# A change to a kernel

A Trainium2 kernel in Tile for eight cores. Each change is traced through the code before it is run; then its result is given, and at the end why.

## The inputs

From the reference program:

~~~python
kernel_name = 'mk_xattn_ffn_d1_seqx_r8_830582'
~~~

The reference program's inputs, by name, type and shape, before any split over the cores:

~~~text
x: bfloat16 [128, 64, 128]
ctx_1024: bfloat16 [128, 64, 128]
L0_xattn_Wq: bfloat16 [128, 128]
L0_xattn_bq: bfloat16 [128]
L0_xattn_Wk: bfloat16 [128, 128]
L0_xattn_bk: bfloat16 [128]
L0_xattn_Wv: bfloat16 [128, 128]
L0_xattn_bv: bfloat16 [128]
L0_xattn_Wo: bfloat16 [128, 128]
L0_xattn_bo: bfloat16 [128]
L0_ffn_weight: bfloat16 [128, 128]
L0_ffn_bias: bfloat16 [128]
L0_ffn_so_conv_w: bfloat16 [32, 4]
L0_ffn_so_conv_b: bfloat16 [32]
L0_ffn_so_gamma: bfloat16 [32]
L0_ffn_so_beta: bfloat16 [32]
L0_ffn_so_lin_w: bfloat16 [128, 32]
L0_ffn_so_lin_b: bfloat16 [128]
L0_ffn_si_conv_w: bfloat16 [32, 4]
L0_ffn_si_conv_b: bfloat16 [32]
L0_ffn_si_gamma: bfloat16 [32]
L0_ffn_si_beta: bfloat16 [32]
L0_ffn_si_lin_w: bfloat16 [128, 32]
L0_ffn_si_lin_b: bfloat16 [128]
~~~

## The kernel

This version passes the check below.

~~~python
import ml_dtypes
import numpy as np
from concourse import mybir
F32 = mybir.dt.float32
BF16 = mybir.dt.bfloat16
ACTF = mybir.ActivationFunctionType
ALU = mybir.AluOpType
AX = mybir.AxisListType
EPS = 1e-5
NEG = -3.0e38
SAFE = 1.0e30
LNEXP = "natural_log_exp_and_others"
def input_shard_spec():
    return {
        "x": (("core_a", "core_b", "hbm"), None, None),
        "ctx_1024": (("core_a", "core_b", "hbm"), None, None),
    }
def _const_bf16():
    ident = np.eye(128, dtype=np.float32)
    ones_row = np.zeros((128, 128), np.float32)
    ones_row[0] = 1.0
    return np.concatenate([ident, ones_row], axis=1).astype(ml_dtypes.bfloat16)
def _const_f32():
    d = np.arange(128)
    mq = ((d[:, None] // 8) % 4 == np.arange(4)[None, :]).astype(np.float32)
    mb = (d[:, None] // 64 == np.arange(2)[None, :]).astype(np.float32)
    mbr = ((d[:, None] // 32) % 2 == np.arange(2)[None, :]).astype(np.float32)
    m4 = (d[:, None] // 4 == np.arange(32)[None, :]).astype(np.float32)
    return np.concatenate([mq, mb, mbr, m4], axis=1)
def _const_late():
    d = np.arange(128)
    fold = (d[:, None] % 64 == d[None, :] % 64).astype(np.float32) / 16.0
    ident = np.eye(128, dtype=np.float32)
    one = np.ones((128, 128), np.float32)
    epsr = np.tile(np.array([[0.0, EPS / 8.0]], np.float32), (128, 8))
    return np.concatenate([fold, ident, one, epsr], axis=1)
def kernel(tc, ins, outs):
    nc = tc.nc
    x, ctx, out = ins["x"], ins["ctx_1024"], outs[0]
    groups = [list(range(8))]
    d_cb = nc.inline_tensor(_const_bf16(), name="d_cb")
    d_cf = nc.inline_tensor(_const_f32(), name="d_cf")
    d_cl = nc.inline_tensor(_const_late(), name="d_cl")
    PE = nc.tensor
    isq = 1.0 / float(np.sqrt(np.float32(8.0)))
    def row(n):
        return ins[n].rearrange("(o d) -> o d", o=1)
    with (
        tc.sbuf_pool(name="w", bufs=1) as wp,
        tc.sbuf_pool(name="big", bufs=1) as bp,
        tc.sbuf_pool(name="work", bufs=3) as kp,
        tc.psum_pool(name="ps", bufs=2) as pp,
    ):
        x_sb = bp.tile([128, 4, 2, 128], BF16, name="x_sb")
        c_sb = bp.tile([128, 8, 128], BF16, name="c_sb")
        cb = wp.tile([128, 256], BF16, name="cb")
        cf = wp.tile([128, 40], F32, name="cf")
        cl = wp.tile([128, 400], F32, name="cl")
        wq = [wp.tile([128, 128], BF16, name="w_" + n) for n in "qkvo"]
        wff = wp.tile([128, 128], BF16, name="wff")
        lin = wp.tile([128, 2, 2, 32], BF16, name="lin")
        rowsA = wp.tile([3, 128], BF16, name="rowsA")
        rowsB = wp.tile([4, 128], BF16, name="rowsB")
        biasb = wp.tile([128, 128], BF16, name="biasb")
        lrow = wp.tile([1, 512], BF16, name="lrow")
        every = wp.tile([128, 8, 2], F32, name="every")
        gath = bp.tile([128, 2, 8, 256], BF16, name="gath")
        gath3 = bp.tile([64, 4, 8, 256], BF16, name="gath3")
        xv = x.rearrange("(G b) (p tt) d -> G (b p) tt d", G=4, tt=2).rearrange("G p tt d -> p G tt d")
        cv = ctx.rearrange("(T b) k d -> T (b k) d", b=2).rearrange("T p d -> p T d")
        nc.scalar.dma_start(out=cb[:], in_=d_cb[:, :])
        nc.sync.dma_start(out=x_sb[:, 0:2, :, :], in_=xv[:, 0:2, :, :])
        xn = x.rearrange("(G b) s d -> G (b s) d", G=4).rearrange("G (tt p) d -> p G tt d", tt=2)
        nc.sync.dma_start(out=x_sb[:, 2, :, :], in_=xn[:, 2, :, :])
        nc.sync.dma_start(out=x_sb[:, 3, :, :], in_=xn[:, 3, :, :])
        nc.scalar.dma_start(out=c_sb[:, 0:4, :], in_=cv[:, 0:4, :])
        nc.sync.dma_start(out=wq[1][:], in_=ins["L0_xattn_Wk"][:, :])
        nc.sync.dma_start(out=wq[0][:], in_=ins["L0_xattn_Wq"][:, :])
        nc.sync.dma_start(out=cf[:], in_=d_cf[:, :])
        nc.sync.dma_start(out=wq[2][:], in_=ins["L0_xattn_Wv"][:, :])
        g = nc.gpsimd
        for i, n in enumerate(["bq", "bk", "bv"]):
            g.dma_start(out=rowsA[i : i + 1, :], in_=row("L0_xattn_" + n))
        nc.sync.dma_start(out=c_sb[:, 4:8, :], in_=cv[:, 4:8, :])
        nc.sync.dma_start(out=wq[3][:], in_=ins["L0_xattn_Wo"][:, :])
        for i, n in enumerate(["so", "si"]):
            g.dma_start(out=rowsB[0:1, i * 32 : i * 32 + 32], in_=row(f"L0_ffn_{n}_gamma"))
            g.dma_start(out=rowsB[1:2, i * 32 : i * 32 + 32], in_=row(f"L0_ffn_{n}_beta"))
            g.dma_start(out=rowsB[2 + i : 3 + i, :], in_=ins[f"L0_ffn_{n}_conv_w"].rearrange("(o g) f -> o (g f)", o=1))
        nc.sync.dma_start(out=lrow[:, 384:512], in_=row("L0_xattn_bo"))
        nc.sync.dma_start(out=cl[:], in_=d_cl[:, :])
        nc.sync.dma_start(out=wff[:], in_=ins["L0_ffn_weight"][:, :])
        for i, n in enumerate(["so", "si"]):
            nc.sync.dma_start(out=lin[:, 0, i, :], in_=ins[f"L0_ffn_{n}_lin_w"][:, :])
            nc.sync.dma_start(out=lrow[:, i * 128 : i * 128 + 128], in_=row(f"L0_ffn_{n}_lin_b"))
        nc.sync.dma_start(out=biasb[:], in_=row("L0_ffn_bias").broadcast_to([128, 128]))
        ident, ones1 = cb[:, 0:128], cb[0:1, 128:256]
        c_mq, c_mb, c_mbr, c_m4 = cf[:, 0:4], cf[:, 4:6], cf[:, 6:8], cf[:, 8:40]
        c_fold, c_idf, c_one1, c_eps = cl[:, 0:128], cl[:, 128:256], cl[0:1, 256:384], cl[0:1, 384:400]
        ET = mybir.EngineType
        with (
            tc.collective(replica_groups=groups, shared_outs=[every[:], gath[:], gath3[:]], sems=7) as cc,
            tc.manual_schedule(engines={ET.PE, ET.DVE, ET.Activation, ET.Pool}),
        ):
            V, A, P = nc.vector, nc.scalar, nc.gpsimd
            A.preload_act_table_set(LNEXP)
            warm = wp.tile([128, 128], BF16, name="warm")
            V.memset(warm[:], 0.0)
            xc_ps = pp.tile([128, 512], F32, name="xc_ps", tag="xc", bufs=1)
            def spin(n, t=None):
                for _ in range(n):
                    PE.matmul(xc_ps[:, 384:512] if t is None else t[:], warm[:], warm[:], start=True, stop=True)
            def late_spin():
                t = pp.tile([128, 128], F32, name="sp_ps", tag="sc", bufs=4)
                return lambda n: spin(n, t)
            spin(34)
            epsc = wp.tile([128, 1], F32, name="epsc")
            V.memset(epsc[:], EPS)
            onec = wp.tile([128, 1], BF16, name="onec")
            V.memset(onec[:], 1.0)
            half = wp.tile([128, 4], F32, name="half")
            V.memset(half[:], -0.5)
            st1 = bp.tile([128, 8, 6], F32, name="st1")
            mv1 = bp.tile([128, 8, 2], F32, name="mv1")
            rs1 = bp.tile([128, 8], F32, name="rs1")
            ve1 = bp.tile([128, 4], F32, name="ve1")
            xn1 = bp.tile([128, 8, 128], BF16, name="xn1")
            x8 = x_sb[:].rearrange("p a b d -> p (a b) d")
            wT = wp.tile([128, 4, 128], BF16, name="wT")
            ctxT = bp.tile([128, 8, 128], BF16, name="ctxT")
            kT = bp.tile([128, 1024], BF16, name="kT")
            vall = bp.tile([128, 8, 16, 2, 9], BF16, name="vall")
            xnT = bp.tile([128, 8, 128], BF16, name="xnT")
            qT = bp.tile([128, 1024], BF16, name="qT")
            qbd = bp.tile([128, 4, 1024], BF16, name="qbd")
            colsA = wp.tile([128, 3], F32, name="colsA")
            for b2 in range(2):
                P.tensor_copy(
                    vall[:, :, :, b2, 8].rearrange("p a b -> p (a b)"), c_mb[:, b2 : b2 + 1].broadcast_to([128, 128]))
            def rsqrt(o, var):
                A.activation(o, var, ACTF.Ln, bias=epsc[:])
                A.activation(o, o, ACTF.Exp, scale=-0.5)
            def stats1(r):
                for i in r:
                    V.bn_stats(st1[:, i, :], x8[:, i, :])
            def aggr1(r):
                for i in r:
                    V.bn_aggr(mv1[:, i, :], st1[:, i, :])
            def apply1(r):
                for i in r:
                    V.tensor_scalar(xn1[:, i, :], x8[:, i, :], mv1[:, i, 0:1], rs1[:, i : i + 1], ALU.subtract, ALU.mult)
            def wtr(i):
                t = pp.tile([128, 128], BF16, name="wT_ps", **({"tag": "av", "bufs": 1} if i == 3 else {"tag": "mm"}))
                PE.transpose(t[:], wq[i][:], ident)
                return lambda f=A.copy: f(wT[:, i, :], t[:])
            def ctx_tr(hf):
                t = pp.tile([128, 4, 128], BF16, name="t_ps", tag="mm")
                for i in range(4):
                    PE.transpose(t[:, i, :], c_sb[:, hf * 4 + i, :], ident)
                d = ctxT[:, hf * 4 : hf * 4 + 4, :]
                return (lambda: A.copy(d, t[:])) if hf == 0 else (lambda: V.tensor_copy(d, t[:]))
            def x_tr(hf):
                t = pp.tile([128, 4, 128], BF16, name="xt_ps", **({"tag": "av", "bufs": 1} if hf else {"tag": "mm"}))
                for i in range(4):
                    PE.transpose(t[:, i, :], xn1[:, hf * 4 + i, :], ident)
                return lambda: V.tensor_copy(xnT[:, hf * 4 : hf * 4 + 4, :], t[:])
            def k_proj(hf):
                t = pp.tile([128, 512], F32, name="k_ps", **({"tag": "sc", "bufs": 4} if hf == 0 else {"tag": "mm"}))
                PE.matmul(t[:], wT[:, 1, :], ctxT[:, hf * 4 : hf * 4 + 4, :], start=True, stop=True)
                return lambda: A.activation(kT[:, hf * 512 : hf * 512 + 512], t[:], ACTF.Identity, bias=colsA[:, 1:2])
            def v_proj(hf):
                t = pp.tile([128, 4, 128], F32, name="v_ps", tag="mm")
                for i in range(4):
                    PE.matmul(t[:, i, :], ctxT[:, hf * 4 + i, :], wT[:, 2, :], start=True, stop=True)
                src = t[:].rearrange("p t (h e) -> p t h e", e=8)
                d = vall[:, hf * 4 : hf * 4 + 4, :, :, :]
                return (
                    lambda: A.activation(d[:, :, :, 0, 0:8], src, ACTF.Copy, scale=c_mb[:, 0:1]),
                    lambda: V.tensor_scalar(d[:, :, :, 1, 0:8], src, c_mb[:, 1:2], None, ALU.mult),
                )
            def q_proj(G, n):
                t = pp.tile([128, 256 * n], F32, name="q_ps", **({"tag": "sc", "bufs": 4} if G < 2 else {"tag": "mm"}))
                for i in range(n):
                    src = xnT[:, (G + i) * 2 : (G + i) * 2 + 2, :]
                    PE.matmul(
                        t[:, i * 256 : i * 256 + 256], wT[:, 0, :],
                        src if G + i >= 2 else src.rearrange("d t p -> d p t"), start=True, stop=True)
                cs = slice(G * 256, (G + n) * 256)
                def ev():
                    if G in (0, 2):
                        V.tensor_scalar(qT[:, cs], t[:], colsA[:, 0:1], None, ALU.add)
                    else:
                        A.activation(qT[:, cs], t[:], ACTF.Identity, bias=colsA[:, 0:1])
                def mask(eng, js, g):
                    gs = slice(g * 256, g * 256 + 256)
                    for j in js:
                        if eng is A:
                            A.mul(qbd[:, j, gs], qT[:, gs], c_mq[:, j : j + 1])
                        else:
                            eng.tensor_scalar(qbd[:, j, gs], qT[:, gs], c_mq[:, j : j + 1], None, ALU.mult)
                return ev, mask
            oT = bp.tile([128, 4, 256], BF16, name="oT")
            rl4 = bp.tile([128, 4, 32], F32, name="rl4")
            mv2 = bp.tile([128, 4, 2, 2], F32, name="mv2")
            rs2 = bp.tile([128, 4, 2], F32, name="rs2")
            chk = bp.tile([128, 4, 32], BF16, name="chk")
            flag = wp.tile([1, 1], mybir.dt.int32, name="flag")
            xb = bp.tile([128, 4, 2, 128], F32, name="xb")
            x1 = bp.tile([128, 4, 2, 128], F32, name="x1")
            fx = bp.tile([128, 4, 2, 2, 128], BF16, name="fx")
            xn2T = bp.tile([128, 4, 2, 128], BF16, name="xn2T")
            bst = bp.tile([128, 2, 6], F32, name="bst")
            cmat = wp.tile([128, 2, 32], BF16, name="cmat")
            S = {}
            XC = [xc_ps, None]
            def scores(G, pair):
                for gq in pair:
                    S["sc", G, gq] = pp.tile([128, 512], F32, name="sc", tag="sc", bufs=4)
                for T2 in range(2):
                    for gq in pair:
                        for b2 in range(2):
                            c0 = G * 256 + T2 * 128 + b2 * 64
                            pr = slice(gq * 32, gq * 32 + 32)
                            PE.matmul(
                                S["sc", G, gq][b2 * 64 : b2 * 64 + 64, T2 * 256 : T2 * 256 + 256],
                                kT[pr, c0 : c0 + 64], qbd[pr, :, c0 : c0 + 64],
                                start=True, stop=True, tile_position=(gq * 32, b2 * 64))
            def ex(G, gq):
                pt = kp.tile([128, 2, 4, 64], BF16, name="pt", tag="pt", bufs=9)
                A.activation(pt[:].rearrange("p b c d -> p (b c d)"), S["sc", G, gq][:], ACTF.Exp, scale=isq)
                S["pt", G, gq] = pt
            def avmm(G, pair):
                if pair == QA:
                    S["av", G] = pp.tile(
                        [128, 2, 2, 8, 9], F32, name="av", **({"tag": "sc", "bufs": 4} if G == 3 else {"tag": "av", "bufs": 1}))
                for T2 in range(2):
                    for j in range(4):
                        for gq in pair:
                            h2, hp = gq // 2, (gq % 2) * 4 + j
                            PE.matmul(
                                S["av", G][h2 * 64 : h2 * 64 + 64, T2, :, hp, :], S["pt", G, gq][:, T2, j, :],
                                vall[:, G * 2 + T2, gq * 4 + j, :, :], start=True, stop=True,
                                tile_position=(0, h2 * 64))
            QA, QB = (0, 2), (1, 3)
            def norm_o(G):
                rl = rl4[:, G, :]
                o = kp.tile([128, 2, 2, 8, 8], BF16, name="o", tag="o")
                avv = S["av", G][:].rearrange("p a b c e -> p (a b c) e")
                V.reciprocal(rl, avv[:, :, 8])
                V.tensor_tensor(
                    o[:].rearrange("p a b c e -> p (a b c) e"), avv[:, :, 0:8],
                    rl.unsqueeze(2).broadcast_to([128, 32, 8]), ALU.mult)
                V.tensor_tensor(chk[:, G, :], rl, avv[:, :, 8], ALU.add)
                S["o", G] = o
            def otr(G):
                oT_ps = pp.tile([128, 256], F32, name="oT_ps", **({"tag": "sc", "bufs": 4} if G == 3 else {"tag": "mm"}))
                for T2 in range(2):
                    for b2 in range(2):
                        for h2 in range(2):
                            c0 = T2 * 128 + b2 * 64
                            PE.matmul(
                                oT_ps[h2 * 64 : h2 * 64 + 64, c0 : c0 + 64],
                                S["o", G][:, T2, b2, :, :].rearrange("p a b -> p (a b)"),
                                ident[:, h2 * 64 : h2 * 64 + 64], start=True, stop=True, tile_position=(0, h2 * 64))
                return lambda: A.copy(oT[:, G, :], oT_ps[:])
            def wo(G):
                t = pp.tile([128, 2, 128], F32, name="wo_ps", **({"tag": "sc", "bufs": 4} if G == 3 else {"tag": "mm"}))
                for tt in range(2):
                    src = oT[:, G, tt * 128 : tt * 128 + 128] if G >= 2 else (
                        oT[:, G, :].rearrange("p (a b) -> p a b", b=2)[:, :, tt])
                    PE.matmul(t[:, tt, :], src, wT[:, 3, :], start=True, stop=True)
                return lambda: V.tensor_tensor(x1[:, G, :, :], t[:], xb[:, G, :, :], ALU.add)
            def ln2a(G):
                ln2s(G)
                ln2g(G)
                ln2r(G)
            def ln2s(G):
                st = kp.tile([128, 2, 6], F32, name="st2", tag="st2")
                for i in range(2):
                    V.bn_stats(st[:, i, :], x1[:, G, i, :])
                S["st", G] = st
            def ln2g(G):
                for i in range(2):
                    V.bn_aggr(mv2[:, G, i, :], S["st", G][:, i, :])
            def ln2r(G):
                mv, rs = mv2[:, G, :, :], rs2[:, G, :]
                if G < 1:
                    ve = kp.tile([128, 2], F32, name="ve2", tag="ve2")
                    V.tensor_scalar(ve[:], mv[:, :, 1], EPS, None, ALU.add)
                    P.tensor_tensor(rs, ve[:], half[:, 0:2], ALU.pow)
                else:
                    rsqrt(rs, mv[:, :, 1])
            def ln2b(G):
                mv, rs = mv2[:, G, :, :], rs2[:, G, :]
                for i in range(2):
                    (V if G > 1 else P).tensor_scalar(
                        fx[:, G, i, 1, :], x1[:, G, i, :], mv[:, i, 0:1], rs[:, i : i + 1], ALU.subtract, ALU.mult)
            def x2tr(G):
                t = pp.tile([128, 2, 128], BF16, name="x2t_ps", **({"tag": "sc", "bufs": 4} if G == 2 else {"tag": "mm"}))
                for tt in range(2):
                    PE.transpose(t[:, tt, :], fx[:, G, tt, 1, :], ident)
                return lambda: A.copy(xn2T[:, G, :, :], t[:])
            def conv(G):
                hf = G // 2
                hs = slice(hf * 64, hf * 64 + 64)
                dst = XC[G % 2]
                PE.matmul(
                    dst[hs, 0:256], cmat[:].rearrange("p a b -> p (a b)"),
                    xn2T[:, G, :, :].rearrange("p a b -> p (a b)"), start=True, stop=True, tile_position=(0, hf * 64))
            def cstat(i):
                V.bn_stats(bst[:, i, :], XC[i][:, 0:256])
            stats1(range(0, 4))
            aggr1(range(0, 4))
            rsqrt(rs1[:, 0:4], mv1[:, 0:4, 1])
            ev_c0 = ctx_tr(0)
            ev_c0()
            stats1(range(4, 6))
            e1 = wtr(1)
            e1()
            e0 = wtr(0)
            e0()
            apply1(range(0, 4))
            stats1(range(6, 8))
            ev_x0 = x_tr(0)
            ca_ps = pp.tile([128, 3], BF16, name="ca_ps", tag="av", bufs=1)
            PE.transpose(ca_ps[:], rowsA[:], ident[0:3, 0:3])
            ev_x0()
            V.tensor_copy(colsA[:], ca_ps[:])
            ev_k0 = k_proj(0)
            ev_k0()
            ev_q0, mask0 = q_proj(0, 1)
            aggr1(range(4, 8))
            spin(4)
            e2 = wtr(2)
            spin(4)
            ev_q1, mask1 = q_proj(1, 1)
            ev_q0()
            mask0(V, (0, 1, 2), 0)
            mask0(A, (3,), 0)
            ev_q1()
            e2(V.tensor_copy)
            rsqrt(rs1[:, 4:8], mv1[:, 4:8, 1])
            spin(6)
            scores(0, QA)
            scores(0, QB)
            va, vb = v_proj(0)
            e3 = wtr(3)
            ev_c1 = ctx_tr(1)
            ex(0, 0)
            mask1(V, range(4), 1)
            e3(V.tensor_copy)
            apply1(range(4, 8))
            spin(8)
            ex(0, 2)
            va()
            vb()
            scores(1, QA)
            spin(3)
            ev_x1 = x_tr(1)
            spin(8)
            ex(0, 1)
            bvb = wp.tile([128, 128], BF16, name="bvb")
            P.tensor_copy(bvb[:], colsA[:, 2:3].broadcast_to([128, 128]))
            ev_x1()
            ev_c1()
            ex(0, 3)
            ev_q2, mask2 = q_proj(2, 2)
            ex(1, 0)
            scores(1, QB)
            ex(1, 2)
            ev_q2()
            mask2(V, range(4), 2)
            ev_k1 = k_proj(1)
            spin(7)
            ex(1, 1)
            P.tensor_copy(rowsB[0:2, 64:128], rowsB[0:2, 0:64])
            avmm(0, QA)
            bo_ps = pp.tile([128, 128], F32, name="bo_ps", tag="mm")
            PE.matmul(bo_ps[:], ones1, lrow[:, 384:512], start=True, stop=False)
            PE.matmul(bo_ps[:], bvb[:], wT[:, 3, :], start=False, stop=True)
            ev_k1()
            mask2(P, (0, 1), 3)
            bo2 = wp.tile([128, 128], F32, name="bo2")
            V.tensor_copy(bo2[:], bo_ps[:])
            spin(6)
            scores(2, QA)
            avmm(0, QB)
            norm_o(0)
            mask2(V, (2, 3), 3)
            ex(1, 3)
            va, vb = v_proj(1)
            for G in range(4):
                P.tensor_tensor(
                    xb[:, G, :, :], x_sb[:, G, :, :], bo2[:].unsqueeze(1).broadcast_to([128, 2, 128]), ALU.add)
            scores(2, QB)
            vb()
            ot = otr(0)
            avmm(1, QA)
            spin(4)
            scores(3, QA)
            avmm(1, QB)
            cb_ps = pp.tile([128, 4], BF16, name="cb_ps", tag="mm")
            PE.transpose(cb_ps[:], rowsB[:], ident[0:4, 0:4])
            colsB = wp.tile([128, 4], F32, name="colsB")
            V.tensor_copy(colsB[:], cb_ps[:])
            for br in range(2):
                P.tensor_scalar(cmat[:, br, :], c_m4, colsB[:, 2 + br : 3 + br], None, ALU.mult)
            ex(2, 0)
            ex(2, 2)
            ot()
            ex(2, 1)
            va()
            ex(2, 3)
            norm_o(1)
            spin(8)
            x1e = wo(0)
            x1e()
            scores(3, QB)
            ot = otr(1)
            ex(3, 0)
            ot()
            ex(3, 2)
            ln2a(0)
            spin(4)
            avmm(2, QA)
            spin(4)
            avmm(2, QB)
            ex(3, 1)
            ex(3, 3)
            avmm(3, QA)
            x1e = wo(1)
            norm_o(2)
            x1e()
            ln2b(0)
            spin(4)
            avmm(3, QB)
            ot = otr(2)
            ot()
            norm_o(3)
            spin(4)
            x1e2 = wo(2)
            x1e2()
            ln2s(1)
            ln2g(1)
            spin(3)
            ot = otr(3)
            ck_ps = pp.tile([1, 128], F32, name="ck_ps", tag="av", bufs=1)
            PE.matmul(ck_ps[:], onec[:], chk[:].rearrange("p a b -> p (a b)"), start=True, stop=True)
            ot()
            ln2r(1)
            ln2b(1)
            x1e3 = wo(3)
            cks = wp.tile([1, 1], F32, name="cks")
            V.tensor_reduce(cks[:], ck_ps[:], axis=AX.X, op=ALU.add)
            V.tensor_scalar(flag[:], cks[:], SAFE, None, ALU.is_le)
            x1e3()
            x2e = x2tr(0)
            x2e()
            spin(22)
            safe = nc.values_load(
                flag[:], engines=[ET.PE, ET.DVE, ET.Activation, ET.Pool, ET.SP], min_val=0, max_val=1)
            ln2a(3)
            ln2s(2)
            ln2g(2)
            with tc.If(safe == 1, preferred_fallthrough_block=False) as branch:
                pass
            with branch.Else():
                dq, dk, dv = (nc.dram_tensor("redo_" + n, [1024, 128], BF16) for n in "qkv")
                nc.sync.dma_start(out=dq[:, :].rearrange("t d -> d t"), in_=qT[:])
                nc.sync.dma_start(out=dk[:, :].rearrange("t d -> d t"), in_=kT[:])
                for t in range(8):
                    for b2 in range(2):
                        nc.sync.dma_start(
                            out=dv[t * 128 + b2 * 64 : t * 128 + b2 * 64 + 64, :].rearrange("k (h e) -> k h e", e=8),
                            in_=vall[b2 * 64 : b2 * 64 + 64, t, :, b2, 0:8])
                for t in range(8):
                    G, T2 = t // 2, t % 2
                    r0 = t * 128
                    qt = kp.tile([128, 128], BF16, name="qt", tag="qt", bufs=1)
                    kb = kp.tile([128, 64 * 128], BF16, name="kb", tag="kb", bufs=1)
                    vb = kp.tile([128, 64 * 128], BF16, name="vb", tag="vb", bufs=1)
                    nc.sync.dma_start(out=qt[:], in_=dq[r0 : r0 + 128, :])
                    for b2 in range(2):
                        rows = slice(r0 + b2 * 64, r0 + b2 * 64 + 64)
                        for d, src in ((kb, dk), (vb, dv)):
                            nc.sync.dma_start(
                                out=d[b2 * 64 : b2 * 64 + 64, :],
                                in_=src[rows, :].rearrange("(o k) d -> o (k d)", o=1).broadcast_to([64, 64 * 128]))
                    pr = kp.tile([128, 16, 64, 8], F32, name="pr", tag="pr", bufs=1)
                    P.tensor_tensor(
                        pr[:], kb[:].rearrange("p (k h e) -> p h k e", h=16, e=8),
                        qt[:].rearrange("p (h e) -> p h e", e=8).unsqueeze(2).broadcast_to([128, 16, 64, 8]), ALU.mult)
                    sc = kp.tile([128, 16, 64], F32, name="rsc", tag="rsc", bufs=1)
                    V.tensor_reduce(sc[:], pr[:], axis=AX.X, op=ALU.add)
                    rm = kp.tile([128, 2, 16], F32, name="rm", tag="rm", bufs=1)
                    V.tensor_reduce(rm[:, 0, :], sc[:], axis=AX.X, op=ALU.max)
                    P.tensor_tensor(sc[:], sc[:], rm[:, 0, :].unsqueeze(2).broadcast_to([128, 16, 64]), ALU.subtract)
                    A.activation(sc[:], sc[:], ACTF.Exp, scale=isq)
                    V.tensor_reduce(rm[:, 1, :], sc[:], axis=AX.X, op=ALU.add)
                    V.reciprocal(rm[:, 1, :], rm[:, 1, :])
                    pv = pr[:].rearrange("p a b c -> p (a b c)").rearrange("p (h e k) -> p h e k", e=8, k=64)
                    P.tensor_tensor(
                        pv, vb[:].rearrange("p (k h e) -> p h e k", h=16, e=8),
                        sc[:].unsqueeze(2).broadcast_to([128, 16, 8, 64]), ALU.mult)
                    oo = kp.tile([128, 16, 8], F32, name="oo", tag="oo", bufs=1)
                    V.tensor_reduce(oo[:], pv, axis=AX.X, op=ALU.add)
                    on = kp.tile([128, 16, 8], BF16, name="on", tag="on", bufs=1)
                    P.tensor_tensor(on[:], oo[:], rm[:, 1, :].unsqueeze(2).broadcast_to([128, 16, 8]), ALU.mult)
                    on_ps = pp.tile([128, 128], BF16, name="on_ps", tag="mm")
                    PE.transpose(on_ps[:], on[:].rearrange("p a b -> p (a b)"), ident)
                    A.copy(oT[:, G, T2 * 128 : T2 * 128 + 128], on_ps[:])
                    if T2:
                        wo(G)()
                        ln2a(G)
                        if G < 2:
                            ln2b(G)
                        if G < 1:
                            x2tr(G)()
            XC[1] = pp.tile([128, 512], F32, name="xc2_ps", tag="sc", bufs=4)
            ln2b(3)
            ln2r(2)
            ln2b(2)
            x1b = bp.tile([128, 4, 2, 128], BF16, name="x1b")
            def resid(G):
                P.tensor_tensor(
                    x1b[:, G, :, :], x1[:, G, :, :], biasb[:].unsqueeze(1).broadcast_to([128, 2, 128]), ALU.add)
            P.tensor_copy(lin[:, 1, :, :], lin[:, 0, :, :])
            resid(0)
            resid(1)
            x2e1 = x2tr(1)
            x2e1()
            conv(0)
            x2e3 = x2tr(3)
            x2e3()
            conv(1)
            x2e2 = x2tr(2)
            x2e2()
            A.preload_act_table(ACTF.Gelu)
            conv(3)
            cstat(1)
            conv(2)
            cstat(0)
            sp = late_spin()
            sp(10)
            pay = wp.tile([128, 2], F32, name="pay")
            V.bn_aggr(pay[:], bst[:].rearrange("p a b -> p (a b)"))
            V.scalar_tensor_tensor(pay[:, 1:2], pay[:, 0:1], pay[:, 0:1], pay[:, 1:2], ALU.mult, ALU.add)
            inc = cc.remote_dma_broadcast_einops(every[:], pay[:], remote_sem=cc.sems[6], repeat="R p f -> S p R f")
            cc.wait_inc(cc.sems[6], inc, acquire=[every[:]])
            lt_ps = pp.tile([128, 128], BF16, name="lt_ps", tag="mm")
            PE.transpose(lt_ps[:], lin[:].rearrange("c a b g -> c (a b g)"), ident)
            LIN = wp.tile([128, 2, 128], BF16, name="LIN")
            for br in range(2):
                V.tensor_scalar(LIN[:, br, :], lt_ps[:], c_mbr[:, br : br + 1], None, ALU.mult)
            resid(2)
            resid(3)
            def full(G):
                fu_ps = pp.tile([128, 2, 128], F32, name="fu_ps", tag="sc", bufs=4)
                for tt in range(2):
                    PE.matmul(fu_ps[:, tt, :], xn2T[:, G, tt, :], wff[:], start=True, stop=True)
                (V.tensor_copy if G == 0 else A.copy)(fx[:, G, :, 0, :], fu_ps[:])
            full(0)
            full(1)
            sp(4)
            s_ps = pp.tile([128, 8, 2], F32, name="s_ps", tag="av", bufs=1)
            s2 = s_ps[:].rearrange("p a b -> p (a b)")
            PE.matmul(s2, c_one1, c_eps, start=True, stop=False)
            PE.matmul(s2, c_fold, every[:].rearrange("p a b -> p (a b)"), start=False, stop=True)
            for G in range(2, 4):
                full(G)
            sp(16)
            sm = kp.tile([128, 2], F32, name="sm", tag="sm")
            V.tensor_reduce(sm[:], s_ps[:].rearrange("p r s -> p s r"), axis=AX.X, op=ALU.add)
            vv = kp.tile([128, 1], F32, name="vv", tag="vv")
            V.scalar_tensor_tensor(vv[:], sm[:, 0:1], sm[:, 0:1], sm[:, 1:2], ALU.mult, ALU.subtract)
            V.tensor_scalar(vv[:], vv[:], -1.0, EPS, ALU.mult, ALU.max)
            rstd = kp.tile([128, 1], F32, name="rstd", tag="rstd")
            P.tensor_tensor(rstd[:], vv[:], half[:, 0:1], ALU.pow)
            xg = bp.tile([128, 512], F32, name="xg")
            for i in range(2):
                V.tensor_scalar(
                    xg[:, i * 256 : i * 256 + 256], XC[i][:, 0:256], sm[:, 0:1], colsB[:, 0:1], ALU.subtract, ALU.mult)
            xa = bp.tile([128, 512], BF16, name="xa")
            def gelu(a, b):
                A.activation(xa[:, a:b], xg[:, a:b], ACTF.Gelu, bias=colsB[:, 1:2], scale=rstd[:])
            gelu(0, 128)
            gelu(128, 256)
            gelu(256, 512)
            A.preload_act_table_set(LNEXP)
            y = bp.tile([128, 2, 2, 128], BF16, name="y")
            y3 = bp.tile([64, 4, 256], BF16, name="y3")
            ov = out.rearrange("(R G b) (p t) d -> G (b p) R (t d)", R=8, G=4, t=2)
            ov3 = out.rearrange("(R G b) s d -> G R (b s) d", R=8, G=4).rearrange(
                "G R (tt p par) d -> G tt p R (par d)", tt=2, par=2)
            lgs = bp.tile([128, 8, 2, 128], F32, name="lgs")
            mx = bp.tile([128, 8, 2, 32], F32, name="mx")
            nm = bp.tile([128, 8, 2], F32, name="nm")
            ll = bp.tile([128, 8, 2], F32, name="ll")
            rl = bp.tile([128, 8, 2], F32, name="rl8")
            T = {}
            def logits(t):
                hf = t // 4
                c0 = (t % 4) * 128
                lg = pp.tile([128, 256], F32, name="lg", tag="sc", bufs=4)
                PE.matmul(lg[:], ones1, lrow[:, 0:256], start=True, stop=False)
                PE.matmul(
                    lg[:], xa[hf * 64 : hf * 64 + 64, c0 : c0 + 128],
                    LIN[hf * 64 : hf * 64 + 64, :, :].rearrange("p a b -> p (a b)"),
                    start=False, stop=True, tile_position=(hf * 64, 0))
                d = lgs[:, t, :, :].rearrange("p a b -> p (a b)")
                T["lg", t] = lg
                return lambda: A.copy(d, lg[:])
            def first(t, br):
                return T["lg", t][:, br * 128 : br * 128 + 128] if t < 2 else lgs[:, t, br, :]
            def vmax(t, r, brs=(1, 0)):
                for br in brs:
                    src = T["lg", t][:, br * 128 : br * 128 + 128] if t < 2 else lgs[:, t, br, :]
                    V.max(mx[:, t, br, r * 8 : r * 8 + 8], src if r == 0 else T["wk", t, br][:])
            def vrep(t, r, brs=(1, 0)):
                for br in brs:
                    if r == 0:
                        T["wk", t, br] = kp.tile([128, 128], F32, name="wk", tag="wk", bufs=4)
                    wk = T["wk", t, br]
                    V.match_replace(
                        wk[:], mx[:, t, br, r * 8 : r * 8 + 8], first(t, br) if r == 0 else wk[:], NEG)
            def exps(t):
                A.mul(nm[:, t, :], mx[:, t, :, 0], -1.0)
                e = kp.tile([128, 2, 128], F32, name="e", tag="e")
                for br in (1, 0):
                    A.activation(
                        e[:, br, :], lgs[:, t, br, :], ACTF.Exp, bias=nm[:, t, br : br + 1],
                        accum_out=ll[:, t, br : br + 1])
                A.activation(rl[:, t, :], ll[:, t, :], ACTF.Ln)
                A.activation(rl[:, t, :], rl[:, t, :], ACTF.Exp, scale=-1.0)
                T["e", t] = e
            def efm(t):
                ef = kp.tile([128, 2, 128], F32, name="ef", tag="ef")
                P.tensor_tensor(ef[:], T["e", t][:], fx[:, t // 2, t % 2, :, :], ALU.mult)
                T["ef", t] = ef
            def diag(t):
                dg = kp.tile([128, 2, 128], BF16, name="dg", tag="dg")
                for br in (1, 0):
                    A.mul(dg[:, br, :], ident, rl[:, t, br : br + 1])
                T["dg", t] = dg
            def gate_pool(t):
                gm = kp.tile([128, 2, 128], BF16, name="gm", tag="gm")
                mk = kp.tile([128, 2, 128], F32, name="mk", tag="mk")
                for br in (1, 0):
                    P.tensor_scalar(mk[:, br, :], lgs[:, t, br, :], mx[:, t, br, 31:32], None, ALU.is_ge)
                P.tensor_tensor(gm[:], mk[:], T["ef", t][:], ALU.mult)
                while todo:
                    todo.pop(0)()
                T["gm", t] = gm
                if t < 6:
                    efm(t + 2)
            todo = []
            def gate_dve(t, br):
                if br == 1:
                    T["gm", t] = kp.tile([128, 2, 128], BF16, name="gm", tag="gm")
                V.scalar_tensor_tensor(
                    T["gm", t][:, br, :], lgs[:, t, br, :], mx[:, t, br, 31:32], T["ef", t][:, br, :],
                    ALU.is_ge, ALU.mult)
            YT = [{"tag": "mm"}, {"tag": "av", "bufs": 1}, {"tag": "mm"}, {"tag": "xc", "bufs": 1}]
            def pre(t):
                G, tt = t // 2, t % 2
                last = G >= 2
                y_ps = pp.tile([64, 2, 128] if last else [128, 1, 128], F32, name="y_ps", **YT[t % 4])
                yp = [y_ps[:, par, :] for par in range(2 if last else 1)]
                if t == 7:
                    y_p1 = pp.tile([64, 128], F32, name="y_p1", tag="sc", bufs=4)
                    yp[1] = y_p1[:]
                for par in range(2 if last else 1):
                    sl = (lambda m: m.rearrange("p (a b) -> p a b", b=2)[:, :, par]) if last else (lambda m: m)
                    PE.matmul(yp[par], sl(ident), x1b[:, G, tt, :], start=par == 0 or t == 7, stop=False)
                T["y", t] = (y_ps, yp)
            def fin(t):
                G, tt = t // 2, t % 2
                gm, dg, (y_ps, yp) = T["gm", t], T["dg", t], T["y", t]
                last = G >= 2
                xt_ps = pp.tile([128, 128], F32, name="xst_ps", tag="sc", bufs=4)
                def acc(lhsT, rhs, stop=False):
                    for par in range(2 if last else 1):
                        w = lhsT.rearrange("p (a b) -> p a b", b=2)[:, :, par] if last else lhsT
                        PE.matmul(yp[par], w, rhs, start=False, stop=stop and (par == 1 or not last or t == 7))
                PE.matmul(xt_ps[:], gm[:, 1, :], dg[:, 1, :], start=True, stop=True)
                xsT = kp.tile([128, 128], BF16, name="xsT", tag="xsT")
                A.copy(xsT[:], xt_ps[:])
                acc(dg[:, 0, :], gm[:, 0, :])
                acc(xsT[:], wff[:], stop=True)
                if t == 7:
                    def ev():
                        V.tensor_copy(y3[:, 3, 0:128], yp[0])
                        A.copy(y3[:, 3, 128:256], yp[1])
                    return ev
                if last:
                    return lambda: A.copy(y3[:, t - 4, :].rearrange("p (a b) -> p a b", a=2), y_ps[:])
                return lambda: A.copy(y[:, G, tt, :], y_ps[:, 0, :])
            def send(G):
                inc = cc.remote_dma_broadcast_einops(
                    gath[:, G, :, :], y[:, G, :, :].rearrange("p a b -> p (a b)"), remote_sem=cc.sems[G],
                    repeat="R p f -> S p R f")
                cc.wait_inc(cc.sems[G], inc, acquire=[gath[:, G, :, :]])
                nc.sync.dma_start(out=ov[G], in_=gath[:, G, :, :])
            def send3(t):
                i, sem = t - 4, cc.sems[t - 2]
                inc = cc.remote_dma_broadcast_einops(
                    gath3[:, i, :, :], y3[:, i, :], remote_sem=sem, repeat="R p f -> S p R f")
                cc.wait_inc(sem, inc, acquire=[gath3[:, i, :, :]])
                nc.sync.dma_start(out=ov3[t // 2, t % 2], in_=gath3[:, i, :, :])
            cp0 = logits(0)
            vmax(0, 0)
            vrep(0, 0)
            cp1 = logits(1)
            cp0()
            exps(0)
            efm(0)
            pre(0)
            yev = {}
            for t in range(7):
                if t > 1:
                    vrep(t, 0)
                vmax(t, 1)
                if t == 0:
                    vmax(1, 0)
                    vrep(1, 0)
                    cp1()
                    logits(2)()
                else:
                    vmax(t + 1, 0)
                exps(t + 1)
                if t == 0:
                    efm(1)
                if t > 0:
                    gate_pool(t - 1)
                if t + 3 < 8:
                    logits(t + 3)()
                if t in (0, 6):
                    diag(t)
                if t == 5:
                    sp2 = late_spin()
                if 0 < t < 6:
                    yev[t - 1] = fin(t - 1)
                    diag(t)
                pre(t + 1)
                if 0 < t < 6:
                    yev[t - 1]()
                if t in (2, 4):
                    todo.append(lambda G=t // 2 - 1: send(G))
                if t == 5:
                    todo.append(lambda: send3(4))
                vrep(t, 1)
                vmax(t, 2)
                vrep(t, 2)
                vmax(t, 3, (1, 0) if t < 6 else (1,))
            sp2(14)
            vrep(7, 0, (1,))
            vmax(6, 3, (0,))
            yev[5] = fin(5)
            yev[5]()
            gate_dve(6, 1)
            mk6 = kp.tile([128, 128], F32, name="mk6")
            P.tensor_scalar(mk6[:], lgs[:, 6, 0, :], mx[:, 6, 0, 31:32], None, ALU.is_ge)
            P.tensor_tensor(T["gm", 6][:, 0, :], mk6[:], T["ef", 6][:, 0, :], ALU.mult)
            send3(5)
            yev[6] = fin(6)
            diag(7)
            yev[6]()
            send3(6)
            for r in range(1, 4):
                vmax(7, r, (1,))
                vrep(7, r - 1, (0,))
                if r < 3:
                    vrep(7, r, (1,))
                else:
                    gate_dve(7, 1)
                vmax(7, r, (0,))
            gate_dve(7, 0)
            fin(7)()
            send3(7)
~~~

## The check

Each version is built for the chip and then run in the instruction-level simulator with its race detector on. The run must end, and the outputs must be finite and agree with the reference within bounds. A version can fail by a data race, a semaphore race, a deadlock, NaN or inf, wrong values, a read of memory that it has not written, or a refusal by the build. The simulator fills memory that was never written with NaN and refuses most reads of bytes that still belong to an earlier tile. Tile gives a tile its slot at its first write; tiles of one tag take their slots in the order in which the code first writes them, while other ready work may be reordered; a deadlock over slots is found when the kernel is built. The race detector takes semaphore waits and drains, with what follows from them, as order. Queue order serves between TensorE's matmuls and transposes, except in the row-tile case below; on another engine it does not order a compute instruction's write after an earlier compute instruction's read, whatever the distance. It also counts as data races, when nothing orders them, two engines on one PSUM bank and 32-partition quadrant, reads included; two matmuls from different row tiles of one tiling mode into one bank and quadrant; and two Pool instructions in which different Q7 cores both read or both write the same 16 partitions, the cores being counted from each operand's start partition. A wait on an engine's compute instruction covers its earlier compute instructions. Most reads of SBUF or PSUM bytes last written under another tensor's name are refused, padding included.

## Change 1, to the kernel above

~~~diff
--- before.py
+++ after.py
@@ -226,7 +226,7 @@
                                 kT[pr, c0 : c0 + 64], qbd[pr, :, c0 : c0 + 64],
                                 start=True, stop=True, tile_position=(gq * 32, b2 * 64))
             def ex(G, gq):
-                pt = kp.tile([128, 2, 4, 64], BF16, name="pt", tag="pt", bufs=9)
+                pt = kp.tile([128, 2, 4, 64], BF16, name="pt", tag="pt", bufs=11)
                 A.activation(pt[:].rearrange("p b c d -> p (b c d)"), S["sc", G, gq][:], ACTF.Exp, scale=isq)
                 S["pt", G, gq] = pt
             def avmm(G, pair):
@@ -375,16 +375,16 @@
             ex(1, 1)
             P.tensor_copy(rowsB[0:2, 64:128], rowsB[0:2, 0:64])
             avmm(0, QA)
+            ev_k1()
+            scores(2, QA)
             bo_ps = pp.tile([128, 128], F32, name="bo_ps", tag="mm")
             PE.matmul(bo_ps[:], ones1, lrow[:, 384:512], start=True, stop=False)
             PE.matmul(bo_ps[:], bvb[:], wT[:, 3, :], start=False, stop=True)
-            ev_k1()
             mask2(P, (0, 1), 3)
             bo2 = wp.tile([128, 128], F32, name="bo2")
             V.tensor_copy(bo2[:], bo_ps[:])
-            spin(6)
-            scores(2, QA)
             avmm(0, QB)
+            scores(2, QB)
             norm_o(0)
             mask2(V, (2, 3), 3)
             ex(1, 3)
@@ -392,7 +392,6 @@
             for G in range(4):
                 P.tensor_tensor(
                     xb[:, G, :, :], x_sb[:, G, :, :], bo2[:].unsqueeze(1).broadcast_to([128, 2, 128]), ALU.add)
-            scores(2, QB)
             vb()
             ot = otr(0)
             avmm(1, QA)
@@ -407,10 +406,10 @@
                 P.tensor_scalar(cmat[:, br, :], c_m4, colsB[:, 2 + br : 3 + br], None, ALU.mult)
             ex(2, 0)
             ex(2, 2)
+            ex(2, 1)
             ot()
-            ex(2, 1)
+            ex(2, 3)
             va()
-            ex(2, 3)
             norm_o(1)
             spin(8)
             x1e = wo(0)
~~~

### Trace

1. Hunks in order.
 - `pt` goes from `bufs=9` to `bufs=11` (SBUF pool `work`, tile 2·4·64 bf16 = 1024 B per partition).
 - `ev_k1()` (ACT, `kT[:, 512:1024]`) and `scores(2, QA)` (tag `sc`) move ahead of `bo_ps` (tag `mm`). `spin(6)` goes. `scores(2, QB)` moves up behind `avmm(0, QB)`.
 - The old `scores(2, QB)` after the `xb` loop goes.
 - On ACT, `ex(2, 1)` passes `ot()`, and `ex(2, 3)` passes `va()`.

2. Space. Two more `pt` slots cost 2048 B per partition. The largest others are `pr` 32 KiB, `kb` and `vb` 16 KiB each, `gath` 8, `gath3` 16, `qbd` 8 and `lgs` 8. The rough sum is 85 KiB for `bp`, 98 for `kp` and 8 for `wp`, about 192 KiB. The Trainium skill's SBUF page gives about 208 KiB usable. The margin is above 5 KiB. PSUM stays at xc 1 + sc 4 + mm 2 + av 1 = 8 banks.

3. Does `scores(2, QA)` read anything not yet written? It reads `kT[pr, c0 : c0 + 64]` with c0 from 512 to 704, written by `ev_k1`, which now stands directly before it. It reads `qbd[pr, :, 512..767]`, written by `mask2(V, range(4), 2)` before `k_proj(1)`. `mask2(P, (0, 1), 3)` and `mask2(V, (2, 3), 3)` write columns 768–1023 only, which `scores(3, ...)` reads later. Both new score positions are behind their writers in the code, so Tile records true read-after-write dependencies.

4. Do the `sc` slots run in a circle? The order is k0, q0, q1, (0,0), (0,2), (0,1), (0,3), (1,0), (1,2), (1,1), (1,3), (2,0), (2,2), (2,1), (2,3). The first four slots hold k0, q0, q1 and (0,0). (2,0) and (2,2) take the banks freed by `ex(1, 0)` and `ex(1, 2)`, already issued. (2,1) and (2,3) need `ex(1, 1)` and `ex(1, 3)`.

5. `ex(1, 3)` now stands after `scores(2, QB)` in the code. Can it be held by it? On ACT its predecessors are `ex(1, 1)` and `ev_k1`. `ev_k1` needs the PE matmul of `k_proj(1)`, ahead of both scores. `ex(1, 3)` needs `scores(1, QB)`, done earlier on PE, and the eighth `pt` slot, which is free. ACT therefore reaches it while PE waits. The printed `scores(3, QA)` has the same shape, standing before `ex(2, 0)` and `ex(2, 2)`, whose inputs are earlier on PE.

6. DVE chain. `bo2` waits for `bo_ps`, behind `scores(2, QA)` on PE. That waits only for `ex(1, 0)`, `ex(1, 2)`, the masks and `ev_k1`. `norm_o(0)` waits for `avmm(0, QB)`, issued before `scores(2, QB)`. Nothing on DVE feeds `ex(1, 3)`, so no cycle runs through DVE.

7. `mm` with two slots: q2, k1, bo, v1, oT0, cb. bo follows `ev_q2`; v1 follows `ev_k1`; oT0 follows the `bo2` copy. `cb_ps` needs v1 or oT0 back. If the oldest, v1, is taken, it needs `vb()` and the later-placed `va()`. `va()` now waits behind `ex(2, 3)`, which needs `scores(2, QB)`, before `cb_ps` on PE. The intervening `ot()` needs `otr(0)`, also earlier. `wo(0)` then finds a bank through `ot()` or the `colsB` copy.

8. `pt` slots: `ex(2, 0)`, `ex(2, 2)`, `ex(2, 1)` are numbers 9, 10, 11. `ex(2, 3)` is number 12 and reuses (0,0), last read by `avmm(0, QA)`. Numbers 13 to 16 for G = 3 reuse (0,2), (0,1), (0,3), (1,0), released by `avmm(0, ...)` and `avmm(1, QA)`, all ahead on PE.

9. PSUM conflicts. The scores of one pair use separate `sc` tiles per row tile, and live tiles hold separate banks. A reused bank was read out by `ex`, whose completion the slot release carries. `bo_ps` accumulates without a matmul into its bank between its two halves. The removed `spin(6)` wrote only `xc_ps[:, 384:512]`, which nothing reads, and no wait left with it.

10. `va()` later: its reader `avmm(2, QA)` reads `vall` for T = 4, 5, and stands after `va()` in the code. `va` and `vb` read one bank from two engines; both stay tracked accesses of one tile, with `vb` first as before. `ot()` still precedes `wo(0)`, the reader of `oT`.

11. Weighing: no fault was found. The riskiest new access is `scores(2, QB)` claiming the bank of (1,3) before `ex(1, 3)` is written down. It is closed by `ex(1, 3)` depending only on `scores(1, QB)` and ACT work fed by earlier PE work. The forecast is a pass.

Verdict before the run: it passes the check (chance of passing: 91 in 100).

### Result

The version passed the check.

## Why change 1 passed

A near version read memory that it had not written, or went out of bounds:

~~~text
concourse.bass_interp.WorkerFailure: Worker process crashed during simulation: 1 (exit code 1), 2 (exit code 1), 3 (exit code 1), 4 (exit code 1), 5 (exit code 1), 6 (exit code 1), 7 (exit code 1), 8 (exit code 1)
Worker 1 raised RuntimeError: Attempt to read data for sbuf tensor kT_208 (id: 34) accessed memory that's uninitialized
(The other workers' errors are in this exception's `raised`, and on stderr.)
~~~

From that version to this one:

~~~diff
--- before.py
+++ after.py
@@ -376,9 +376,9 @@
             P.tensor_copy(rowsB[0:2, 64:128], rowsB[0:2, 0:64])
             avmm(0, QA)
+            ev_k1()
             scores(2, QA)
             bo_ps = pp.tile([128, 128], F32, name="bo_ps", tag="mm")
             PE.matmul(bo_ps[:], ones1, lrow[:, 384:512], start=True, stop=False)
             PE.matmul(bo_ps[:], bvb[:], wT[:, 3, :], start=False, stop=True)
-            ev_k1()
             mask2(P, (0, 1), 3)
             bo2 = wp.tile([128, 128], F32, name="bo2")
~~~

The change pulls `scores(2, QA)` forward, and that call reads `kT[pr, c0 : c0 + 64]` for c0 = 512 to 704. Those columns have one writer, `ev_k1()`, an ACT activation into `kT[:, 512:1024]`. Tile tracks a read against the writers traced before it, so the write has to stand earlier in the code. Here `ev_k1()` comes directly before `scores(2, QA)`, and the PE matmul waits for the activation.

The near version differs only in that line's place: `ev_k1()` stood after the two `bo_ps` matmuls, behind the scores. No writer of the upper half of `kT` had then been traced when the matmul was, so nothing made it wait. The message names tensor `kT_208` as uninitialized, which fits that half. The rule comes from the code's trace order and the message together.

The other operand was already safe: `mask2(V, range(4), 2)` fills `qbd` columns 512 to 767 before `k_proj(1)`. `scores(2, QB)` reads the same columns and stands after both writers. The moved `sc` claims wait only for `ex(1, 0)`, `ex(1, 2)`, `ex(1, 1)` and `ex(1, 3)`, whose scores are all earlier on PE, so the slots close no cycle.

The trace in hindsight. The forecast was right. Step 3 decided it: "written by `ev_k1`, which now stands directly before it" is the line whose displacement broke the near version.

Step 6 is false in "Nothing on DVE feeds `ex(1, 3)`": `mask1(V, range(4), 1)` writes the `qbd` columns that `scores(1, QB)` reads for it. That mask stands before the `bo2` copy in DVE order, so there is still no cycle through DVE.

Step 11 holds on `ex(1, 3)`, since the free `pt` slot of step 5 adds no wait. It ranks the bank claim of `scores(2, QB)` as the riskiest access; the run points to the `kT` read.

Step 2's 192 KiB is a rough sum, not a full count; the build accepted the space. The pass settles the slot doubts of steps 4 to 8 for the build and simulator; a chip was not run.

To carry over. When a matmul is moved earlier in a Tile kernel, check for each operand slice that its writer still stands before it in the code, since a later writer gives the read nothing to wait for.
